# A change to a kernel

A Trainium2 kernel in raw Bass. Each change is traced through the code before it is run; then its result is given, and at the end why.

## The kernel

This version passes the check below. Parts that the changes do not touch are left out, as marked.

~~~python
import math
from collections import namedtuple
from contextlib import ExitStack, contextmanager
import numpy as np
import concourse.bass as bass
from concourse import mybir
P = 128
RING = 16
HALF = RING // 2
BUFS = 4
BATCH = 4
AHEAD = 1
# ... lines 13 to 41 left out
def tiles_of(stack, nc):
    def sbuf(name, shape, dtype=FP32):
        return stack.enter_context(nc.sbuf_tensor(f"{name}_{nc.next_id()}", shape, dtype))
    def psum(name, shape=(P, 512), dtype=FP32):
        return stack.enter_context(nc.psum_tensor(f"{name}_{nc.next_id()}", list(shape), dtype))
    return sbuf, psum
def aggregate(nc, g, table, features, weights, heads, first_pass, softmax=False):
    chunks = math.ceil(features / P)
    width = features // chunks
    share = features // heads
    with ExitStack() as stack:
        sbuf, psum = tiles_of(stack, nc)
# ... lines 54 to 62 left out
        sums = [psum(f"sums{n}") for n in range(BUFS)]
        gathered_names = [f"gathered{k}" for k in range(RING)]
        with phase(nc, "index_ready", "issued", "scaled", "onehot_ready", "summed", "added", "own",
# ... lines 66 to 68 left out
            def _(pool):
                def gather(i, k):
# ... lines 71 to 73 left out
                    pool.sem_inc(s.issued, 1)
# ... lines 75 to 85 left out
            def _(act):
                act.sem_inc(s.scaled, RING)
# ... lines 88 to 97 left out
                with act.Fori(0, g.tiles // RING) as i:
                    for k in range(RING):
# ... lines 100 to 104 left out
                        act.wait_ge(s.summed, i * RING + (k + 1))
                        for h in range(heads):
# ... lines 107 to 109 left out
                            last = nc.scalar.activation(scaled_rows[:, k % BUFS, part], rows[:, k, part],
                                                        ACT.Copy, scale=weight)
                        last.then_inc(s.scaled, 1)
# ... lines 113 to 121 left out
            def _(pe):
                pe.sem_inc(s.summed, BUFS)
                with pe.Fori(0, g.tiles // RING) as i:
                    for k in range(RING):
# ... lines 126 to 129 left out
                        for c in range(chunks):
                            last = nc.tensor.matmul(
# ... lines 132 to 134 left out
                        if softmax:
                            last = nc.tensor.matmul(
                                sums[b][0:heads, chunks * P:(chunks + 1) * P],
                                edge_weight[:, k // BATCH, k % BATCH, :], onehots[:, b, :], start=True, stop=True)
                        last.then_inc(s.summed, 1)
            @block.vector
            def _(dve):
# ... lines 142 to 144 left out
                def exponents(batch, tile, before, use):
                    slots = slice(batch * BATCH, (batch + 1) * BATCH)
# ... lines 147 to 149 left out
                    to, rest = exponent[:, batch, :, :], bound[:]
# ... lines 151 to 156 left out
                    nc.vector.scalar_tensor_tensor(to, to, 0.2, to, ALU.mult, ALU.max).then_inc(s.own, 1)
                    dve.wait_ge(s.own, before * 2 + 2)
                    nc.vector.tensor_tensor(to, to, rest, ALU.subtract).then_inc(s.exponent_ready, 1)
                if first_pass:
                    if softmax:
                        nc.vector.memset(g.z, 0.0)
                    nc.vector.memset(g.acc[0:width, 0:chunks, :], 0.0).then_inc(s.added, BUFS)
                else:
                    dve.sem_inc(s.added, BUFS)
# ... lines 166 to 169 left out
                with dve.Fori(0, g.tiles // RING) as i:
                    for k in range(RING):
# ... lines 172 to 184 left out
                        dve.wait_ge(s.summed, i * RING + (BUFS + k + 1))
                        dve.wait_ge(s.added, i * RING + (BUFS + k))
                        last = nc.vector.tensor_tensor(
# ... lines 188 to 190 left out
                        if softmax:
                            last = nc.vector.tensor_tensor(
                                g.z[:, window], g.z[:, window],
                                sums[k % BUFS][0:heads, chunks * P:(chunks + 1) * P], ALU.add)
                        last.then_inc(s.added, 1)
def scatter_by_source(nc, g, support, spare, histogram, first_pass):
    with ExitStack() as stack:
        sbuf, psum = tiles_of(stack, nc)
# ... lines 199 to 215 left out
        with phase(nc, "zeroed", "x_loaded0", "x_loaded1", "row_loaded0", "row_loaded1", "own", "index_ready",
# ... lines 217 to 221 left out
            def _(pool):
# ... lines 223 to 235 left out
                with pool.Fori(0, g.tiles // RING) as i:
                    for k in range(RING):
# ... lines 238 to 243 left out
                        pool.sem_inc(s.issued, 1)
# ... lines 245 to 253 left out
            def _(sync):
                with sync.Fori(0, g.tiles // RING) as i:
                    for h in range(2):
                        base = sync.value_load(g.half_base[0:1, bass.ds(i * 2 + h, 1)], min_val=0,
                                               max_val=(g.blocks - 1) * P)
                        sync.wait_ge(s.multiplied, i * RING + HALF * (h + 1))
# ... lines 260 to 270 left out
            def _(act):
                act.sem_inc(s.cross_copied, 2)
                act.sem_inc(s.rows_ready, 2)
                def copy_rows(i, k):
                    act.wait_ge(s.multiplied, i * RING + (RING + k + 1))
                    act.wait_ge(scattered[k % HALF], i * 32 + 16 * (k // HALF + 2))
                    nc.scalar.copy(rows[:, k % HALF, :], rows_bank[k % 2][:, 0:g.features]).then_inc(s.rows_ready, 1)
                with act.Fori(0, g.tiles // RING) as i:
                    for k in range(RING):
# ... lines 280 to 284 left out
                        nc.scalar.copy(cross[:, k % BUFS, :], cross_bank[k % 2][:, 0:P]).then_inc(s.cross_copied, 1)
# ... lines 286 to 289 left out
            def _(pe):
                pe.sem_inc(s.crossed, BUFS)
                pe.sem_inc(s.multiplied, RING)
                def multiply(i, k):
# ... lines 294 to 297 left out
                    nc.tensor.matmul(rows_bank[k % 2][:, 0:g.features], cross[:, k % BUFS, :],
                                     x_window[:, k // HALF, :], start=True, stop=True).then_inc(s.multiplied, 1)
# ... lines 300 to 316 left out
            def _(dve):
# ... lines 318 to 320 left out
                else:
                    dve.sem_inc(s.counted, 2)
                dve.sem_inc(s.matrices, RING)
                for slot in range(HALF):
                    dve.wait_ge(scattered[slot], 32)
                def index_half(i, h, ahead):
                    dve.wait_ge(row_loaded[h], i * 16 + 16 * (ahead + 1))
                    for k in range(HALF):
                        last = nc.vector.scalar_tensor_tensor(
# ... lines 330 to 332 left out
                    last.then_inc(s.own, 1)
# ... lines 334 to 384 left out
def aggregate_windows(nc, g, table, features, weights, heads, softmax=False):
    windows(nc, g, lambda first: aggregate(nc, g, table, features, weights, heads, first, softmax),
            (g.offset, g.base_float, g.base, g.offset_dram, g.base_float_dram, g.last_window))
def linker(engine, sem):
    count = [0]
    def link(instruction):
        count[0] += 1
        instruction.then_inc(sem, 1)
        engine.wait_ge(sem, count[0])
    link.count = count
# ... lines 395 to 401 left out
def set_up(nc, g, t):
    with ExitStack() as stack:
        sbuf, psum = tiles_of(stack, nc)
# ... lines 405 to 419 left out
        turned = psum("turned")
        groups = g.tiles // HALF
        hid = t.L3_gnn_mw2.shape[0]
        with phase(nc, "loaded", "x_loaded", "iota", "own", "relu", "added", "gated", "kept",
                   "turned", "wide", "stored") as (block, s):
            @block.sync
            def _(sync):
# ... lines 427 to 442 left out
                sync.wait_ge(s.kept, 1)
# ... lines 444 to 466 left out
            def _(pe):
                pe.wait_ge(s.kept, 1)
# ... lines 469 to 475 left out
            def _(dve):
# ... lines 477 to 508 left out
                nc.vector.tensor_reduce(small[:, 2:3], g.reset[:], AXX, ALU.min).then_inc(s.kept, 1)
# ... lines 510 to 527 left out
def degrees(nc, g, histogram):
    with ExitStack() as stack:
        sbuf, psum = tiles_of(stack, nc)
# ... lines 531 to 537 left out
        with phase(nc, "own", "counted", "turned", "rooted", "degree") as (block, s):
            @block.tensor
            def _(pe):
                pe.wait_ge(s.counted, 1)
                for b in range(g.blocks):
                    nc.tensor.matmul(values[:, b, :], histogram[:, b * P:(b + 1) * P],
                                     g.identity[0:3, 0:3], start=True, stop=True)
                    last = nc.tensor.matmul(ends[:, b, :], running[:, b * P:(b + 1) * P],
                                            g.identity[0:3, 0:3], start=True, stop=True)
                last.then_inc(s.turned, 1)
# ... lines 548 to 573 left out
def segmented_scan(nc, g, values, out, columns, largest):
# ... lines 575 to 577 left out
    with ExitStack() as stack:
        sbuf, psum = tiles_of(stack, nc)
# ... lines 580 to 582 left out
        turned = psum("turned")
        with phase(nc, "own", "ended", "turned", "carried", "returned") as (block, s):
# ... lines 585 to 593 left out
            def _(dve):
                link = linker(dve, s.own)
                nc.vector.memset(row[:, 0:1], start)
                for c in range(columns):
                    last = nc.vector.tensor_tensor_scan(out[:, :, c], first[:], values[:, :, c], start, op0, op1)
# ... lines 599 to 607 left out
def gather_logits(nc, g, table, heads, out):
    with ExitStack() as stack:
        sbuf, _ = tiles_of(stack, nc)
        rows = sbuf("rows", [P, RING, heads])
        index = sbuf("index", [P, RING], INT32)
        with phase(nc, "index_ready", "issued", "copied", "gathered0", "gathered1") as (block, s):
            gathered = [s.gathered0, s.gathered1]
            @block.gpsimd
            def _(pool):
                with pool.Fori(0, g.tiles // RING) as i:
                    for k in range(RING):
                        if k % HALF == 0:
                            pool.wait_ge(s.index_ready, i * 2 + (k // HALF + 1))
                            pool.sem_inc(s.issued, 1)
# ... lines 622 to 656 left out
def to_edges(nc, g, values, columns, scratch, spread, out):
# ... lines 658 to 668 left out
    segmented_scan(nc, g, spread, out, columns, False)
def attention_bound(nc, g, heads):
    with ExitStack() as stack:
        sbuf, psum = tiles_of(stack, nc)
# ... lines 673 to 677 left out
        turned = psum("turned")
# ... lines 679 to 745 left out
        aggregate_windows(nc, g, table, features, g.alpha, heads, softmax=True)
        normalisers(nc, g, heads)
def normalisers(nc, g, heads):
    banks, per_bank = 4, 4
    with ExitStack() as stack:
        _, psum = tiles_of(stack, nc)
        turned = [psum(f"turned{n}") for n in range(banks)]
        groups = [range(b, min(b + per_bank, g.blocks)) for b in range(0, g.blocks, per_bank)]
        with phase(nc, "turned", "added") as (block, s):
            @block.tensor
            def _(pe):
                for n, group in enumerate(groups):
                    if n >= banks:
                        pe.wait_ge(s.added, n - banks + 1)
                    for k, b in enumerate(group):
                        last = nc.tensor.matmul(turned[n % banks][0:heads, k * P:(k + 1) * P],
                                                g.alpha_self[:, b, 0:heads], g.identity[:], start=True, stop=True)
                    last.then_inc(s.turned, 1)
            @block.vector
            def _(dve):
                for n, group in enumerate(groups):
                    here = slice(group[0] * P, (group[-1] + 1) * P)
                    dve.wait_ge(s.turned, n + 1)
                    nc.vector.tensor_tensor(g.z[:, here], g.z[:, here], turned[n % banks][0:heads, 0:len(group) * P],
# ... lines 770 to 772 left out
def attention(nc, g, table, heads, scratch_sums, scratch_pair, scratch_one, scratch_planes):
    both = 2 * heads
    with ExitStack() as stack:
        sbuf, psum = tiles_of(stack, nc)
        logit = sbuf("logit", [P, g.tiles, heads])
        best = sbuf("best", [P, g.tiles, heads])
        whole, size = g.acc[:].rearrange("p c n -> p (c n)"), g.tiles * both
        spread = whole[:, 0:size].rearrange("p (i v) -> p i v", v=both)
        pair = whole[:, size:2 * size].rearrange("p (i v) -> p i v", v=both)
        node = sbuf("node", [P, g.blocks, heads])
        node_self = sbuf("node_self", [P, g.blocks, heads])
        node_pair = sbuf("node_pair", [P, g.blocks, both])
# ... lines 785 to 787 left out
        a_src, a_dst = g.self_logits[:, :, 0:heads], g.self_logits[:, :, heads:both]
        d_node, m_node = node_pair[:, :, 0:heads], node_pair[:, :, heads:both]
# ... lines 790 to 807 left out
        to_edges(nc, g, node_pair, both, scratch_pair, spread, pair)
        with phase(nc, "own", "logits", "exponents") as (block, s):
            @block.vector
            def _(dve):
# ... lines 812 to 814 left out
                nc.vector.tensor_tensor(logit[:], logit[:], pair[:, :, heads:both], ALU.subtract
# ... lines 816 to 834 left out
def lay_out_weights(nc, g, exponents, inverse, spare, heads, planes):
# ... lines 836 to 838 left out
    product = spare[:, 0:heads * g.tiles].rearrange("p (h i) -> p h i", h=heads)
    with ExitStack() as stack:
        sbuf, psum = tiles_of(stack, nc)
        by_tile = sbuf("by_tile", [rows, heads, groups, P])
        turned = [psum(f"turned{n}") for n in range(BUFS)]
        with phase(nc, "product", "stored", "loaded", "turned", "copied") as (block, s):
            jobs = [(h, n) for h in range(heads) for n in range(groups)]
            @block.sync
            def _(sync):
                sync.wait_ge(s.product, 1)
                for h in range(heads):
                    sync.dma_start(planes[h].rearrange("(p i) -> p i", p=P), product[:, h, :]).then_inc(s.stored, 16)
# ... lines 851 to 855 left out
            def _(pe):
                pe.wait_ge(s.loaded, 16 * heads)
                for n, (h, k) in enumerate(jobs):
                    if n >= BUFS:
                        pe.wait_ge(s.copied, n - BUFS + 1)
# ... lines 861 to 863 left out
            def _(dve):
                if inverse is None:
                    nc.vector.tensor_copy(product, exponents[:].rearrange("p i h -> p h i")).then_inc(s.product, 1)
                else:
                    nc.vector.tensor_tensor(product, exponents[:].rearrange("p i h -> p h i"),
                                            inverse.rearrange("p i h -> p h i"), ALU.mult).then_inc(s.product, 1)
                for n, (h, k) in enumerate(jobs):
                    dve.wait_ge(s.turned, n + 1)
                    nc.vector.tensor_copy(g.alpha[:, h, k * rows:(k + 1) * rows],
# ... lines 873 to 878 stand in the diff
    both = spec.own == "x"
    own_rows = spec.own is not None and not both
    turn = spec.own is not None and spec.finish != "last"
    residual = spec.finish in ("relu", "add", "weight_sum", "last")
    columns = spec.columns
# ... lines 884 to 889 stand in the diff
        return bass.ds(i * body + j, 1)
    with ExitStack() as stack:
# ... lines 892 to 915 stand in the diff
            loaded, stored = [s.loaded0, s.loaded1], [s.stored0, s.stored1]
            transfers = COPIES if both else 1
            if both or own_rows:
                @block.sync
                def _(sync):
                    with sync.Fori(0, g.blocks // body) as i:
                        for h in range(2):
                            sync.wait_ge(s.finished, i * body + (h + 1) * group)
                            for q in range(transfers):
                                table = spec.support[q] if both else spec.own
                                to = (support_rows[:, h, :, q, :] if both
                                      else rows[:, h * group:(h + 1) * group, :])
                                sync.dma_start(to, table[nodes(i, h * group, group), 0:spec.features]
                                               .rearrange("(b p) f -> p b f", p=P)).then_inc(loaded[h], 16)
            if not residual:
                @block.gpsimd
                def _(pool):
                    pool.sem_inc(s.out_free, body)
                    with pool.Fori(0, g.blocks // body) as i:
                        for h in range(2):
                            pool.wait_ge(s.finished, i * body + (body + (h + 1) * group))
                            pool.dma_start(
                                spec.store[nodes(i, h * group, group), :].rearrange("(b p) f -> p b f", p=P),
                                out[:, h * group:(h + 1) * group, 0:spec.stored_columns]
                            ).then_inc(stored[h], 16)
                        for h in range(2):
                            pool.wait_ge(stored[h], i * 16 + 16)
                            pool.sem_inc(s.out_free, group)
            def wait_loaded(engine, i, j):
                if j % group == 0:
# ... lines 946 to 955 stand in the diff
                                       ).then_inc(s.scaled, 1)
                    elif not turn:
                        act.wait_ge(s.multiplied, i * body + (j + 1))
                        nc.scalar.copy(aggregate_left[:, b, :, :], g.acc[0:width, 0:chunks, nodes(i, j)]
                                       ).then_inc(s.copied, 1)
                    elif spec.heads:
                        share = spec.features // spec.heads
                        wait_loaded(act, i, j)
                        act.wait_ge(s.turned, i * body + (j + 1))
                        for h in range(spec.heads):
                            part = slice(h * share, (h + 1) * share)
                            last = nc.scalar.activation(
                                own_scaled[:, b, part], rows[:, j, part], ACT.Copy,
# ... lines 969 to 983 stand in the diff
                            last = nc.scalar.activation(left[:, b, c, :], sums[:, b, c, :],
# ... lines 985 to 1001 stand in the diff
                        pe.wait_ge(s.scaled, i * body + (j + 1))
                    else:
                        wait_loaded(pe, i, j)
                    if both:
                        pe.wait_ge(s.left_ready, i * body + (j + 1))
                    else:
                        pe.wait_ge(s.summed, i * body + (j + 1))
                    for c in range(chunks):
                        part = slice(c * width, (c + 1) * width)
                        if both:
                            source = x_rows[:, b, part]
                        else:
                            source = own_scaled[:, b, part] if spec.heads else rows[:, j, part]
                        last = nc.tensor.matmul(turned[b][0:width, c * P:(c + 1) * P], source,
                                                g.identity[:], start=True, stop=True)
                    if spec.heads:
                        for c in range(chunks):
                            last = nc.tensor.matmul(turned[b][:, (chunks + c) * P:(chunks + c + 1) * P],
                                                    selector[:, c, :], g.z[:, nodes(i, j)],
# ... lines 1021 to 1040 stand in the diff
                                                    aggregate_left[:, b, c, :], g.identity[:],
                                                    start=True, stop=True)
                    else:
                        factors = []
                        if turn:
                            factors += [(left[:, b, c, :], spec.factor[0], c) for c in range(chunks)]
                        if both or not turn:
                            factors += [(aggregate_left[:, b, c, :], spec.factor[-1], c)
                                        for c in range(chunks)]
                        for n, (lhs, matrix, c) in enumerate(factors):
                            last = nc.tensor.matmul(product[b][:, 0:columns], lhs, matrix[:, c, 0:columns],
                                                    start=(n == 0), stop=(n == len(factors) - 1))
                    last.then_inc(s.multiplied, 1)
# ... lines 1054 to 1063 stand in the diff
                if spec.heads:
                    share, per_chunk = spec.features // spec.heads, width * spec.heads // spec.features
                    nc.vector.memset(selector[:], 0.0).then_inc(s.selector_zeroed, 1)
                    dve.wait_ge(s.selector_zeroed, 1)
                    for c in range(chunks):
                        own_heads = g.identity[0:spec.heads, c * per_chunk:(c + 1) * per_chunk]
                        last = nc.vector.tensor_copy(
                            selector[:, c, 0:width].rearrange("h (a v) -> h a v", a=per_chunk),
# ... lines 1072 to 1081 stand in the diff
                        nc.vector.tensor_tensor(two_sums[:, b, :, :], here[:, 0:2, :], here[:, 2:4, :], ALU.add
                                                ).then_inc(s.pairs_added, 1)
                        dve.wait_ge(s.pairs_added, i * body + (j + 1))
                        dve.wait_ge(s.multiplied, i * body + (j + 1))
# ... lines 1086 to 1092 stand in the diff
                                                    view(turned[b]), ALU.add).then_inc(s.own_added, 1)
# ... lines 1094 to 1100 stand in the diff
                                                    view(turned[b]), ALU.add).then_inc(s.summed, 1)
                with dve.Fori(0, g.blocks // body) as i:
                    done = [0]
                    def link(instruction):
# ... lines 1105 to 1118 stand in the diff
                                link(nc.vector.tensor_tensor(to, got, spec.bias[:], ALU.add))
                                link(nc.vector.scalar_tensor_tensor(x, to, 0.0, x, ALU.max, ALU.add))
                            elif spec.finish == "add":
                                link(nc.vector.tensor_tensor(to, got, spec.bias[:], ALU.add))
                                link(nc.vector.tensor_tensor(x, x, to, ALU.add))
                            elif spec.finish == "weight_sum":
                                link(nc.vector.scalar_tensor_tensor(to, spec.bias[:], g.weight_sum[:, blk(i, j)],
                                                                    got, ALU.mult, ALU.add))
                                link(nc.vector.tensor_tensor(x, x, to, ALU.add))
                            else:
                                link(nc.vector.tensor_tensor(to, got, rows[:, j, :], ALU.add))
                                link(nc.vector.scalar_tensor_tensor(x, to, g.root_degree[:, blk(i, j)], x,
                                                                    ALU.mult, ALU.add))
                            dve.sem_inc(s.issued, 1)
                            nc.vector.bn_stats(g.stats[:, blk(i, j), :].rearrange("p a v -> p (a v)"), x
                                               ).then_inc(s.finished, 1)
                            continue
                        if j % group == 0:
                            dve.wait_ge(s.out_free, i * body + (j + group))
                        if spec.finish == "scale":
                            link(nc.vector.scalar_tensor_tensor(to, got, g.root_degree[:, blk(i, j)],
                                                                spec.bias[:], ALU.mult, ALU.add))
                            nc.vector.tensor_scalar(to, to, g.root_degree[:, blk(i, j)], None, ALU.mult
                                                    ).then_inc(s.finished, 1)
                        else:
                            n = 2 * spec.stored_columns - columns
                            nc.vector.tensor_copy(
                                g.self_logits[:, blk(i, j), 0:columns - n].rearrange("p a v -> p (a v)"), got[:, n:])
                            n = spec.stored_columns
                            nc.vector.tensor_copy(to[:, 0:n], got[:, 0:n]).then_inc(s.finished, 1)
def project(nc, g, spec):
    chunks = g.features // P
    columns = spec.columns
# ... lines 1152 to 1157 stand in the diff
        return bass.ds(i * body + j, 1)
# ... lines 1159 to 1173 stand in the diff
            @block.sync
            def _(sync):
                if not product_of:
                    for n, (dram, tile, b) in enumerate(spec.norm_stores):
                        sync.wait_ge(s.normed, b)
                        sync.dma_start(dram, tile).then_inc(stored[0], 16)
                    sync.wait_ge(stored[0], 16 * len(spec.norm_stores))
                    return
# ... lines 1182 to 1188 stand in the diff
                    for h in range(2):
                        sync.wait_ge(stored[h], i * 16 + 16)
                        sync.sem_inc(s.out_free, group)
            @block.scalar
            def _(act):
                act.wait_ge(s.variance_ready, 1)
# ... lines 1195 to 1238 stand in the diff
            @block.vector
            def _(dve):
                link = linker(dve, s.own)
                mean_even, mean_odd = g.stats[:, :, 1], g.stats[:, :, 4]
                link(nc.vector.tensor_tensor(mean[:], mean_even, mean_odd, ALU.add))
                link(nc.vector.tensor_scalar(mean[:], mean[:], 0.5, None, ALU.mult))
                link(nc.vector.tensor_tensor(spread[:], mean_even, mean_odd, ALU.subtract))
                link(nc.vector.scalar_tensor_tensor(spread[:], spread[:], 0.25, spread[:], ALU.mult, ALU.mult))
                link(nc.vector.tensor_tensor(variance[:], g.stats[:, :, 2], g.stats[:, :, 5], ALU.add))
                link(nc.vector.scalar_tensor_tensor(variance[:], variance[:], 1.0 / g.features, spread[:],
                                                    ALU.mult, ALU.add))
                link(nc.vector.tensor_scalar(variance[:], variance[:], 1e-5, None, ALU.add))
# ... lines 1251 to 1275 stand in the diff
                            nc.vector.tensor_scalar(to, to, g.root_degree[:, blk(i, j)], None, ALU.mult
                                                    ).then_inc(s.finished, 1)
                        else:
                            n = 2 * spec.stored_columns - columns
                            nc.vector.tensor_copy(
                                g.self_logits[:, blk(i, j), 0:columns - n].rearrange("p a v -> p (a v)"), got[:, n:])
                            n = spec.stored_columns
                            nc.vector.tensor_copy(to[:, 0:n], got[:, 0:n]).then_inc(s.finished, 1)
# ... lines 1284 to 1294 left out
def attention_factor(nc, factor, weight, att_src, att_dst, stack):
    heads, share = att_src.shape
    n = heads * share
    sbuf, _ = tiles_of(stack, nc)
    with ExitStack() as inner:
        sbuf, _ = tiles_of(inner, nc)
        att = sbuf("att", [P, 2, n])
        each = sbuf("each", [P, 2, n])
        with phase(nc, "own", "loaded") as (block, s):
# ... lines 1304 to 1310 left out
            def _(dve):
                link = linker(dve, s.own)
                dve.wait_ge(s.loaded, 48)
                for c in range(2):
                    for k in range(2):
                        link(nc.vector.tensor_tensor(each[:, c, :], factor[:, c, 0:n], att[:, k, :], ALU.mult))
                        link(nc.vector.tensor_reduce(factor[:, c, n + k * heads:n + (k + 1) * heads],
                                                     each[:, c, :].rearrange("p (h v) -> p h v", h=heads),
                                                     AXX, ALU.add))
def build_program(nc, t, output):
    nodes, features, edges = t.nodes, t.x.shape[1], t.edges
    tiles, blocks = sizes(nodes, edges)
    g = Graph()
    g.nodes, g.features, g.tiles, g.blocks = nodes, features, tiles, blocks
    padded, slots = blocks * P, tiles * P
    heads, hidden = t.L1_gnn_att_src1.shape
# ... lines 1327 to 1340 left out
    scratch = {n: dram(f"scratch{n}", [slots, n]) for n in (2 * heads, heads, 2, 1)}
    segment = {n: dram(f"segment{n}", [slots, n]) for n in (heads, 1)}
    planes = dram("planes", [heads, slots])
    with ExitStack() as stack:
        sbuf, _ = tiles_of(stack, nc)
# ... lines 1346 to 1358 left out
        g.earlier = sbuf("earlier", [P, P])
        g.keep = sbuf("keep", [P, tiles])
# ... lines 1361 to 1380 left out
        def spec(**fields):
            base = dict(features=features, own=None, heads=0, factor=None, feature_bias=None, rectify=False,
                        columns=features, bias=None, store=None, stored_columns=features)
# ... lines 1384 to 1409 left out
        with inner as held:
            factor = part("factor", [P, 2, features + 2 * heads])
            attention_factor(nc, factor, t.L1_gnn_W1, t.L1_gnn_att_src1, t.L1_gnn_att_dst1, held)
            project(nc, g, spec(factor=factor, columns=features + 2 * heads, store=rows1,
# ... lines 1414 to 1417 left out
        with inner as held:
# ... lines 1419 to 1424 left out
            combine(nc, g, spec(own=rows1, heads=heads, factor=[factor], feature_bias=bias, rectify=True,
                                columns=hidden + 2, store=rows2, stored_columns=hidden + 1, finish="logits"))
# ... lines 1427 to 1440 left out
        project(nc, g, spec(finish="norm", norm_stores=norm_store))
# ... lines 1442 to 1449 left out
        with inner:
# ... lines 1451 to 1460 left out
            combine(nc, g, spec(own=gcn[2], finish="last"))
# ... lines 1462 to 1466 left out
        project(nc, g, spec(finish="norm", norm_stores=out_stores))
def zero_scratch(nc, g, scratch):
    with ExitStack() as stack:
        sbuf, _ = tiles_of(stack, nc)
# ... lines 1471 to 1498 left out
    before = np.concatenate([np.full(1, -1, dst.dtype), dst[:-1]])
# ... lines 1500 to 1502 left out
    arrays.update(x=x, src_flat=src.reshape(1, -1), src_tile=by_tile(src), src_chunk=src.reshape(P, tiles), dst_tile=by_tile(dst),
                  dst_chunk=dst.reshape(P, tiles), before_chunk=before.reshape(P, tiles),
                  weight_tile=by_tile(pad(inputs["edge_weight"], 0)),
                  attr_tile=by_tile(pad(inputs["edge_weight1"], 0)))
# ... lines 1507 to 1514 left out
    t.update(nodes=inputs["x"].shape[0], edges=inputs["src"].shape[0])
# ... lines 1516 to 1519 left out
~~~

## The check

Each version is built for the chip and then run in the instruction-level simulator with its race detector on. The run must end, and the outputs must be finite and agree with the reference within bounds. A version can fail by a data race, a semaphore race, a deadlock, NaN or inf, wrong values, a read of memory that it has not written, or a refusal by the build. The simulator fills memory that was never written with NaN and refuses most reads of bytes that still belong to an earlier tile.

## Change 1, to the kernel above

~~~diff
--- before.py
+++ after.py
@@ -873,6 +873,13 @@
                                           turned[n % BUFS][:, 0:rows]).then_inc(s.copied, 1)
 def steps(blocks):
     return max(n for n in range(2, 12, 2) if blocks % n == 0)
+def ring_of(body):
+    depth = max(2, body // 2)
+    return depth, min(2, depth - 1)
+def slots_in_psum(psum, count, columns):
+    each = 512 // columns
+    banks = [psum(f"slots{n}") for n in range(math.ceil(count / each))]
+    return [banks[n // each][:, n % each * columns:(n % each + 1) * columns] for n in range(count)]
 def combine(nc, g, spec):
     chunks = math.ceil(spec.features / P)
     width = spec.features // chunks
@@ -884,6 +891,7 @@
     chain_length = {"relu": 2, "add": 2, "weight_sum": 2, "last": 2, "scale": 1, "logits": 0}[spec.finish]
     body = steps(g.blocks)
     group = body // 2
+    depth, ahead = ring_of(body)
     def nodes(i, j, count=1):
         return bass.ds(i * (body * P) + j * P, count * P)
     def blk(i, j):
@@ -892,24 +900,28 @@
         sbuf, psum = tiles_of(stack, nc)
         if both:
             support_rows = sbuf("support_rows", [P, 2, group, COPIES, spec.features])
-            two_sums = sbuf("two_sums", [P, 2, 2, spec.features])
-            support_sum = sbuf("support_sum", [P, 2, spec.features])
-            support_bank = [psum(f"support_bank{n}") for n in range(2)]
-            x_rows = sbuf("x_rows", [P, 2, spec.features])
+            two_sums = sbuf("two_sums", [P, depth, 2, spec.features])
+            support_sum = sbuf("support_sum", [P, depth, spec.features])
+            x_rows = sbuf("x_rows", [P, depth, spec.features])
         if own_rows:
             rows = sbuf("rows", [P, body, spec.features])
         if spec.heads:
-            own_scaled = sbuf("own_scaled", [P, 2, spec.features])
-            unscaled = sbuf("unscaled", [width, 2, chunks, P])
+            own_scaled = sbuf("own_scaled", [P, depth, spec.features])
+            unscaled = sbuf("unscaled", [width, depth, chunks, P])
             selector = sbuf("selector", [spec.heads, chunks, P])
-        sums = sbuf("sums", [width, 2, chunks, P])
-        left = sbuf("left", [width, 2, chunks, P])
-        aggregate_left = sbuf("aggregate_left", [width, 2, chunks, P])
+        if turn and not both:
+            sums = sbuf("sums", [width, depth, chunks, P])
+        if turn:
+            left = sbuf("left", [width, depth, chunks, P])
+        if both or not turn:
+            aggregate_left = sbuf("aggregate_left", [width, depth, chunks, P])
         out = sbuf("out", [P, body, columns])
-        turned = [psum(f"turned{n}") for n in range(2)]
-        product = [psum(f"product{n}") for n in range(2)]
+        turned = slots_in_psum(psum, depth, chunks * P * (2 if spec.heads or both else 1))
+        product = slots_in_psum(psum, depth, columns)
         def view(tile):
             return tile[0:width, 0:chunks * P].rearrange("p (c n) -> p c n", c=chunks)
+        def second_view(tile):
+            return tile[0:width, chunks * P:2 * chunks * P].rearrange("p (c n) -> p c n", c=chunks)
         with phase(nc, "own", "issued", "loaded0", "loaded1", "scaled", "copied", "turned", "summed", "left_ready",
                    "pairs_added", "selector_zeroed", "selector_ready", "own_added", "support_summed", "support_turned", "multiplied", "finished", "out_free",
                    "stored0", "stored1") as (block, s):
@@ -946,10 +958,10 @@
                     engine.wait_ge(loaded[j // group], i * (16 * transfers) + 16 * transfers)
             @block.scalar
             def _(act):
-                act.sem_inc(s.left_ready, 2)
-                act.sem_inc(s.copied, 2)
+                act.sem_inc(s.left_ready, depth)
+                act.sem_inc(s.copied, depth)
                 def first_stage(i, j):
-                    b = j % 2
+                    b = j % depth
                     if both:
                         act.wait_ge(s.turned, i * body + (j + 1))
                         nc.scalar.copy(x_rows[:, b, :], g.x[:, blk(i, j), :].rearrange("p a f -> p (a f)")
@@ -969,15 +981,15 @@
                                 scale=g.alpha_self[:, blk(i, j), h:h + 1].rearrange("p a b -> p (a b)"))
                         last.then_inc(s.scaled, 1)
                 def second_stage(i, j):
-                    b = j % 2
+                    b = j % depth
                     if both:
-                        act.wait_ge(s.turned, i * body + (j + 3))
+                        act.wait_ge(s.turned, i * body + (j + 1 + depth))
                         act.wait_ge(s.multiplied, i * body + (j + 1))
                         nc.scalar.copy(left[:, b, :, :], view(turned[b])).then_inc(s.left_ready, 1)
                         act.wait_ge(s.support_turned, i * body + (j + 1))
-                        nc.scalar.copy(aggregate_left[:, b, :, :], view(support_bank[b])).then_inc(s.copied, 1)
+                        nc.scalar.copy(aggregate_left[:, b, :, :], second_view(turned[b])).then_inc(s.copied, 1)
                     elif turn:
-                        act.wait_ge(s.summed, i * body + (j + 3))
+                        act.wait_ge(s.summed, i * body + (j + 1 + depth))
                         act.wait_ge(s.multiplied, i * body + (j + 1))
                         for c in range(chunks):
                             bias = spec.feature_bias[:, c:c + 1] if spec.feature_bias is not None else 0.0
@@ -985,17 +997,18 @@
                                                         ACT.Relu if spec.rectify else ACT.Identity, bias=bias)
                         last.then_inc(s.left_ready, 1)
                 with act.Fori(0, g.blocks // body) as i:
-                    first_stage(i, 0)
+                    for j in range(ahead):
+                        first_stage(i, j)
                     for j in range(body):
-                        if j + 1 < body:
-                            first_stage(i, j + 1)
+                        if j + ahead < body:
+                            first_stage(i, j + ahead)
                         second_stage(i, j)
             @block.tensor
             def _(pe):
-                pe.sem_inc(s.turned, 2)
-                pe.sem_inc(s.multiplied, 2)
+                pe.sem_inc(s.turned, depth)
+                pe.sem_inc(s.multiplied, depth)
                 def turn_rows(i, j):
-                    b = j % 2
+                    b = j % depth
                     if not turn:
                         return
                     if spec.heads or both:
@@ -1021,20 +1034,20 @@
                                                     start=True, stop=True)
                     last.then_inc(s.turned, 1)
                     if both:
-                        pe.wait_ge(s.support_summed, i * body + (j + 3))
+                        pe.wait_ge(s.support_summed, i * body + (j + 1 + depth))
                         pe.wait_ge(s.copied, i * body + (j + 1))
                         for c in range(chunks):
-                            last = nc.tensor.matmul(support_bank[b][:, c * P:(c + 1) * P],
+                            last = nc.tensor.matmul(turned[b][:, (chunks + c) * P:(chunks + c + 1) * P],
                                                     support_sum[:, b, c * P:(c + 1) * P], g.identity[:],
                                                     start=True, stop=True)
                         last.then_inc(s.support_turned, 1)
                 def multiply(i, j):
-                    b = j % 2
+                    b = j % depth
                     if turn:
-                        pe.wait_ge(s.left_ready, i * body + (j + 3))
+                        pe.wait_ge(s.left_ready, i * body + (j + 1 + depth))
                     if both or not turn:
-                        pe.wait_ge(s.copied, i * body + (j + 3))
-                    pe.wait_ge(s.finished, i * body + (body + j - 1))
+                        pe.wait_ge(s.copied, i * body + (j + 1 + depth))
+                    pe.wait_ge(s.finished, i * body + (body + j + 1 - depth))
                     if spec.finish == "last":
                         for c in range(chunks):
                             last = nc.tensor.matmul(product[b][:, c * P:(c + 1) * P],
@@ -1054,10 +1067,11 @@
                 if spec.heads:
                     pe.wait_ge(s.selector_ready, 1)
                 with pe.Fori(0, g.blocks // body) as i:
-                    turn_rows(i, 0)
+                    for j in range(ahead):
+                        turn_rows(i, j)
                     for j in range(body):
-                        if j + 1 < body:
-                            turn_rows(i, j + 1)
+                        if j + ahead < body:
+                            turn_rows(i, j + ahead)
                         multiply(i, j)
             @block.vector
             def _(dve):
@@ -1072,10 +1086,10 @@
                             own_heads.unsqueeze(2).to_broadcast([spec.heads, per_chunk, share]))
                     last.then_inc(s.selector_ready, 1)
                 dve.sem_inc(s.finished, body)
-                dve.sem_inc(s.summed, 2)
-                dve.sem_inc(s.support_summed, 2)
+                dve.sem_inc(s.summed, depth)
+                dve.sem_inc(s.support_summed, depth)
                 def add_own(i, j):
-                    b = j % 2
+                    b = j % depth
                     if both:
                         wait_loaded(dve, i, j)
                         here = support_rows[:, j // group, j % group, :, :]
@@ -1086,7 +1100,7 @@
                         nc.vector.tensor_tensor(support_sum[:, b, :], two_sums[:, b, 0, :], two_sums[:, b, 1, :],
                                                 ALU.add).then_inc(s.support_summed, 1)
                     elif turn:
-                        dve.wait_ge(s.turned, i * body + (j + 3))
+                        dve.wait_ge(s.turned, i * body + (j + 1 + depth))
                         dve.wait_ge(s.left_ready, i * body + (j + 1))
                         if spec.heads:
                             nc.vector.tensor_tensor(unscaled[:, b, :, :], g.acc[0:width, 0:chunks, nodes(i, j)],
@@ -1094,7 +1108,7 @@
                             dve.wait_ge(s.own_added, i * body + (j + 1))
                             nc.vector.tensor_tensor(
                                 sums[:, b, :, :], unscaled[:, b, :, :],
-                                turned[b][0:width, chunks * P:2 * chunks * P].rearrange("p (c n) -> p c n", c=chunks),
+                                second_view(turned[b]),
                                 ALU.mult).then_inc(s.summed, 1)
                         else:
                             nc.vector.tensor_tensor(sums[:, b, :, :], g.acc[0:width, 0:chunks, nodes(i, j)],
@@ -1105,14 +1119,15 @@
                         done[0] += 1
                         instruction.then_inc(s.own, 1)
                         dve.wait_ge(s.own, i * (body * chain_length) + done[0])
-                    add_own(i, 0)
+                    for j in range(ahead):
+                        add_own(i, j)
                     for j in range(body):
-                        if j + 1 < body:
-                            add_own(i, j + 1)
+                        if j + ahead < body:
+                            add_own(i, j + ahead)
                         if spec.finish == "last":
                             wait_loaded(dve, i, j)
-                        dve.wait_ge(s.multiplied, i * body + (j + 3))
-                        got, to = product[j % 2][:, 0:columns], out[:, j, :]
+                        dve.wait_ge(s.multiplied, i * body + (j + 1 + depth))
+                        got, to = product[j % depth][:, 0:columns], out[:, j, :]
                         x = g.x[:, blk(i, j), :].rearrange("p a f -> p (a f)")
                         if residual:
                             if spec.finish == "relu":
@@ -1152,6 +1167,8 @@
     product_of = spec.finish != "norm"
     body = steps(g.blocks)
     group = body // 2
+    depth, ahead = ring_of(body)
+    further = min(ahead + 1, depth - 1)
     def nodes(i, j, count=1):
         return bass.ds(i * (body * P) + j * P, count * P)
     def blk(i, j):
@@ -1159,15 +1176,15 @@
     with ExitStack() as stack:
         sbuf, psum = tiles_of(stack, nc)
         if product_of:
-            left = sbuf("left", [P, 2, chunks, P])
-            normal = sbuf("normal", [P, 2, g.features])
+            left = sbuf("left", [P, depth, chunks, P])
+            normal = sbuf("normal", [P, depth, g.features])
             out = sbuf("out", [P, body, columns])
         mean = sbuf("mean", [P, g.blocks])
         variance = sbuf("variance", [P, g.blocks])
         spread = sbuf("spread", [P, g.blocks])
         root = sbuf("root", [P, g.blocks])
-        turned = [psum(f"turned{n}") for n in range(2)]
-        product = [psum(f"product{n}") for n in range(2)]
+        turned = slots_in_psum(psum, depth, chunks * P)
+        product = slots_in_psum(psum, depth, columns)
         with phase(nc, "own", "variance_ready", "root_ready", "normed", "kept", "turned", "left_ready",
                    "multiplied", "biased", "finished", "out_free", "stored0", "stored1") as (block, s):
             stored = [s.stored0, s.stored1]
@@ -1182,7 +1199,7 @@
                 sync.sem_inc(s.out_free, body)
                 with sync.Fori(0, g.blocks // body) as i:
                     for h in range(2):
-                        sync.wait_ge(s.finished, i * body + ((h + 1) * group + 2))
+                        sync.wait_ge(s.finished, i * body + ((h + 1) * group + depth))
                         sync.dma_start(
                             spec.store[nodes(i, h * group, group), :].rearrange("(b p) f -> p b f", p=P),
                             out[:, h * group:(h + 1) * group, 0:spec.stored_columns]).then_inc(stored[h], 16)
@@ -1195,44 +1212,46 @@
                 nc.scalar.activation(root[:], variance[:], ACT.Sqrt).then_inc(s.root_ready, 1)
                 if not product_of:
                     return
-                act.sem_inc(s.left_ready, 2)
-                act.sem_inc(s.kept, 2)
+                act.sem_inc(s.left_ready, depth)
+                act.sem_inc(s.kept, depth)
                 def keep(i, j):
                     act.wait_ge(s.normed, i * body + (j + 1))
-                    nc.scalar.copy(g.x[:, blk(i, j), :].rearrange("p a f -> p (a f)"), normal[:, j % 2, :]
+                    nc.scalar.copy(g.x[:, blk(i, j), :].rearrange("p a f -> p (a f)"), normal[:, j % depth, :]
                                    ).then_inc(s.kept, 1)
                 with act.Fori(0, g.blocks // body) as i:
-                    keep(i, 0)
+                    for j in range(ahead):
+                        keep(i, j)
                     for j in range(body):
-                        if j + 1 < body:
-                            keep(i, j + 1)
-                        act.wait_ge(s.turned, i * body + (j + 3))
+                        if j + ahead < body:
+                            keep(i, j + ahead)
+                        act.wait_ge(s.turned, i * body + (j + 1 + depth))
                         act.wait_ge(s.multiplied, i * body + (j + 1))
-                        nc.scalar.copy(left[:, j % 2, :, :],
-                                       turned[j % 2][:, 0:chunks * P].rearrange("p (c n) -> p c n", c=chunks)
+                        nc.scalar.copy(left[:, j % depth, :, :],
+                                       turned[j % depth][:, 0:chunks * P].rearrange("p (c n) -> p c n", c=chunks)
                                        ).then_inc(s.left_ready, 1)
             if product_of:
                 @block.tensor
                 def _(pe):
-                    pe.sem_inc(s.turned, 2)
-                    pe.sem_inc(s.multiplied, 2)
+                    pe.sem_inc(s.turned, depth)
+                    pe.sem_inc(s.multiplied, depth)
                     def turn_rows(i, j):
                         pe.wait_ge(s.normed, i * body + (j + 1))
                         pe.wait_ge(s.left_ready, i * body + (j + 1))
                         for c in range(chunks):
-                            last = nc.tensor.matmul(turned[j % 2][:, c * P:(c + 1) * P],
-                                                    normal[:, j % 2, c * P:(c + 1) * P],
+                            last = nc.tensor.matmul(turned[j % depth][:, c * P:(c + 1) * P],
+                                                    normal[:, j % depth, c * P:(c + 1) * P],
                                                     g.identity[:], start=True, stop=True)
                         last.then_inc(s.turned, 1)
                     with pe.Fori(0, g.blocks // body) as i:
-                        turn_rows(i, 0)
+                        for j in range(ahead):
+                            turn_rows(i, j)
                         for j in range(body):
-                            if j + 1 < body:
-                                turn_rows(i, j + 1)
-                            pe.wait_ge(s.left_ready, i * body + (j + 3))
+                            if j + ahead < body:
+                                turn_rows(i, j + ahead)
+                            pe.wait_ge(s.left_ready, i * body + (j + 1 + depth))
                             pe.wait_ge(s.finished, i * body + (j + 1))
                             for c in range(chunks):
-                                last = nc.tensor.matmul(product[j % 2][:, 0:columns], left[:, j % 2, c, :],
+                                last = nc.tensor.matmul(product[j % depth][:, 0:columns], left[:, j % depth, c, :],
                                                         spec.factor[:, c, 0:columns],
                                                         start=(c == 0), stop=(c == chunks - 1))
                             last.then_inc(s.multiplied, 1)
@@ -1251,25 +1270,26 @@
                 dve.sem_inc(s.variance_ready, 1)
                 dve.wait_ge(s.root_ready, 1)
                 inverse_root(nc, link, variance, root, spread)
-                dve.sem_inc(s.finished, 2)
+                dve.sem_inc(s.finished, depth)
                 def normalise(i, j):
                     x = g.x[:, blk(i, j), :].rearrange("p a f -> p (a f)")
                     if product_of:
                         dve.wait_ge(s.kept, i * body + (j + 1))
                         dve.wait_ge(s.turned, i * body + (j + 1))
-                    nc.vector.tensor_scalar(normal[:, j % 2, :] if product_of else x, x, mean[:, blk(i, j)],
+                    nc.vector.tensor_scalar(normal[:, j % depth, :] if product_of else x, x, mean[:, blk(i, j)],
                                             root[:, blk(i, j)], ALU.subtract, ALU.mult).then_inc(s.normed, 1)
                 with dve.Fori(0, g.blocks // body) as i:
-                    normalise(i, 0)
+                    for j in range(further):
+                        normalise(i, j)
                     for j in range(body):
-                        if j + 1 < body:
-                            normalise(i, j + 1)
+                        if j + further < body:
+                            normalise(i, j + further)
                         if not product_of:
                             continue
-                        dve.wait_ge(s.multiplied, i * body + (j + 3))
+                        dve.wait_ge(s.multiplied, i * body + (j + 1 + depth))
                         if j % group == 0:
                             dve.wait_ge(s.out_free, i * body + (j + group))
-                        got, to = product[j % 2][:, 0:columns], out[:, j, :]
+                        got, to = product[j % depth][:, 0:columns], out[:, j, :]
                         if spec.finish == "scale":
                             nc.vector.tensor_tensor(to, got, spec.bias[:], ALU.add).then_inc(s.biased, 1)
                             dve.wait_ge(s.biased, i * body + (j + 1))
~~~

### Trace

1. Hunks in order.
- New `ring_of(body)`: `depth = max(2, body // 2)`, `ahead = min(2, depth - 1)`. New `slots_in_psum`: `each = 512 // columns` slots are packed per PSUM bank.
- `combine`: takes `depth, ahead`.
- `combine` buffers: SBUF rings go from 2 to `depth`. `support_bank` is removed. `sums`, `left` and `aggregate_left` become conditional. `turned` and `product` come from `slots_in_psum`. New `second_view`.
- ACT: initial `left_ready` and `copied` become `depth`; `b = j % depth`; waits `j + 3` become `j + 1 + depth`; the `aggregate_left` copy reads `second_view(turned[b])`; lookahead is `ahead`.
- PE: initial `turned` and `multiplied` become `depth`; support matmuls write the second half of `turned[b]`; the `finished` wait becomes `body + j + 1 - depth`; lookahead.
- DVE: initial `summed` and `support_summed` become `depth`; waits; `product[j % depth]`; lookahead.
- `project`: `depth`, `ahead`, `further`; rings `left` and `normal`; `turned` and `product` from `slots_in_psum`; the sync `finished` wait gains `+ depth`; ACT, PE and DVE counts and lookaheads change.

2. Sizes. The values of `g.blocks` and `features` are left out. `body` is even, from 2 to 10. Bodies 2, 4, 6, 8, 10 give depth 2, 2, 3, 4, 5 and ahead 1, 1, 2, 2, 2. In every case `depth` divides `body`, so `j % depth` continues correctly across trips of `Fori`. `attention_factor` loops `for c in range(2)` over `factor` of shape `[P, 2, features + 2 * heads]`, and `project` has `chunks = g.features // P`. This points to features = 256 and chunks = 2.

3. PSUM layout in the first `project` call (`columns=features + 2 * heads`), with features = 256.
- `turned`: columns 2·128 = 256, `each` = 2. Slots 0 and 1 are columns 0:256 and 256:512 of one bank, on all 128 partitions.
- `product`: columns 256 + 2·heads exceed 256, so `each` = 1, one bank per slot.
- Depth 5 needs 3 + 5 = 8 banks, which fits if nothing else holds PSUM.
- With features = 128, `each` would be 4 and slots 0 and 1 would still share a bank.
The old code gave each slot a whole bank through `psum(f"turned{n}")`.

4. Counts in `project`, with depth D.
- PE `turn_rows(j)` waits `left_ready >= i*body + j + 1`. The initial value is D, so this needs the ACT copy of block j − D, the last reader of slot j % D.
- ACT waits `turned >= j + 1 + D`, which is the turn of block j, and `multiplied >= j + 1`, which is the multiply of block j − D, the last reader of `left[:, j % D]`.
- The PE multiply waits `left_ready >= j + 1 + D` (copy j) and `finished >= j + 1` (finish of j − D).
- Sync waits `finished >= (h+1)*group + D`, which matches the initial D.
At the level of addresses each slot is ordered.

5. Deadlock in `project`? Take D = 4, ahead 2, further 3, body 8.
- DVE issues normalise 0, 1, 2. At j = 0 it issues normalise 3 (waits `kept >= 4`, `turned >= 4`, both met by the initial 4), then waits `multiplied >= 5`.
- PE turns 0, 1, 2, and multiply 0 needs copy 0. ACT runs keep 0, 1, 2 (needing `normed >= 3`, met) and then copy 0.
- At j = 1, normalise 4 needs `kept >= 5` and `turned >= 5`, that is keep 0 and turn 0, both done.
- At j = 7 no lookahead is issued, and trip 1 starts with normalise 8, needing keep 4.
For D = 2, ahead = further = 1, which is the old schedule. No cycle appears.

6. Does a bank in `project` see two engines at once? Run D = 2, block 0.
- PE issues `turn_rows(0, 0)` into columns 0:256 and raises `turned` to 3.
- It goes on to `turn_rows(0, 1)`, which waits only `normed >= 2` and `left_ready >= 2`. The second is met by the initial 2. The matmuls write columns 256:512 of the same bank.
- ACT passes `keep(0)` and `keep(1)` (`normed >= 2`), then `turned >= 3` and `multiplied >= 1`, and runs `nc.scalar.copy(left[:, 0], turned[0][:, 0:chunks * P]...)`.
- That read waits on turn 0 only. Turn 1 waits on no ACT copy.
So the TensorE write to slot 1 and the ScalarE read of slot 0 are unordered, in one bank and on the same quadrants. For D = 4 or 5 the same holds: turn 1 waits `left_ready >= 2`, met by the initial D, and copy 0 waits `turned >= 1 + D`. The Trainium skill, "PSUM — Partial Sum Buffer", states that two engines on one bank × quadrant collide even on disjoint columns, and that PSUM must be guarded by bank rather than by address. This is a bank conflict on the first trip, for every depth.

7. Written-bits. A `start=True` matmul clears the written bits of its whole bank on the quadrants it writes. Each `turned` matmul is a single group with start and stop, so it overwrites and loses nothing. A `product` group (`start=(c == 0)`) is issued as consecutive matmuls, and the same page says matmuls start and complete in program order. No other group starts inside it, even where two product slots share a bank. Values are not spoiled this way.

8. `product` sharing a bank. With `columns=features` = 256, `each` = 2. PE multiply j + 1 waits for the finish of block j + 1 − D only, while DVE reads `product[j % depth]` for block j. For j = 0, slots 0 and 1 share a bank and nothing orders the two accesses. This is a second conflict of the same kind, met in later calls.

9. `combine` with `both`. `turned` has 512 columns, one bank per slot. PE writes the first half and raises `turned`. It then waits `support_summed >= j + 1 + D` and `copied >= j + 1` and writes `turned[b][:, (chunks + c) * P:...]`. ACT reads `view(turned[b])` after `turned >= j + 1 + D`. The PE waits do not include `left_ready` for block j, so the support write into the second half is unordered with the ACT read of the first half. Formerly `support_bank` was a separate bank. This is a third conflict.

10. `combine` remaining checks.
- The `finished` wait `body + j + 1 - depth` with initial `body` means the finish of block j − D. At D = 2 it equals the old `body + j - 1`.
- Conditional buffers: `sums` is used under `elif turn` (not both), `left` under `both` or `turn`, and `aggregate_left` under `both or not turn`. `both` implies `turn` unless the finish is "last", and the printed "last" call has `own=gcn[2]`.
- Bank total: with `both` and columns 256, D = 5 gives 5 + 3 = 8 banks. With heads and columns `hidden + 2`, a value above 256 would need 2D banks, 10 at D = 5, which is too many. `hidden` and `blocks` are left out, so this total cannot be formed.
- SBUF growth is some KiB per ring, and the base total is also left out.

11. Weighing. Semaphore counts and slot reuse are consistent, and no deadlock was found. The unordered same-bank accesses of steps 6, 8 and 9 follow from printed lines for any size, and step 6 comes at the first `project` call. A refusal for PSUM or SBUF space would come earlier, but it depends on unseen sizes and is only possible. The forecast is a data race, a PSUM bank conflict between the TensorE write of `turned[1]` and the ScalarE read of `turned[0]`.

Verdict before the run: it fails with a data race (chance of passing: 14 in 100).

### Result

The version failed with a data race.

~~~text
PsumBankConflict: PSUM bank conflict (core 0): PE WRITE(slots0_3018) and the earlier Activation READ(slots0_3018) both use PSUM bank 0, partitions 0-31, and nothing orders them: the earlier instruction is Activation instruction #1680 and engine PE is only synchronized with Activation instructions through #1677.
Prior Instruction I-3129 : ACT TensorCopy wait:S[multiplied_3041]>=R[Activation_tmp_3095] out=[dt.float32@left_3015_set:[[1280, 128], [1, 256]]] in=[dt.float32@slots0_3018_set:[[512, 128], [1, 256]]]  update:S[left_ready_3034]++1
Current Instruction I-3278 :  PE Matmult wait:S[copied_3031]>=R[PE_tmp_3268] out=[dt.float32@slots0_3018_set+256:[[512, 128], [1, 128]]] in=[dt.float32@identity_68_set:[[128, 128], [1, 128]], dt.float32@support_sum_3013_set:[[1280, 128], [1, 128]]] start_tensor_calc=True stop_tensor_calc=True tile_size=(128, 128) tile_position=(0, 0) 
~~~

## Trying a fix

Step 9 found this: the ACT copy into `left_3015` reads columns 0:256 of `slots0_3018`, while the PE support matmul writes from column 256 of bank 0, waiting only on `copied`. Reuse needs the same bank guard; steps 6 and 8 name the packed `turned` and `product` slots.

~~~diff
--- before.py
+++ after.py
@@ -878,7 +878,5 @@
     return depth, min(2, depth - 1)
 def slots_in_psum(psum, count, columns):
-    each = 512 // columns
-    banks = [psum(f"slots{n}") for n in range(math.ceil(count / each))]
-    return [banks[n // each][:, n % each * columns:(n % each + 1) * columns] for n in range(count)]
+    return [psum(f"slots{n}")[:, 0:columns] for n in range(count)]
 def combine(nc, g, spec):
     chunks = math.ceil(spec.features / P)
@@ -918,5 +916,5 @@
         out = sbuf("out", [P, body, columns])
         turned = slots_in_psum(psum, depth, chunks * P * (2 if spec.heads or both else 1))
-        product = slots_in_psum(psum, depth, columns)
+        product = slots_in_psum(psum, 2, columns)
         def view(tile):
             return tile[0:width, 0:chunks * P].rearrange("p (c n) -> p c n", c=chunks)
@@ -986,6 +984,6 @@
                         act.wait_ge(s.turned, i * body + (j + 1 + depth))
                         act.wait_ge(s.multiplied, i * body + (j + 1))
+                        act.wait_ge(s.support_turned, i * body + (j + 1))
                         nc.scalar.copy(left[:, b, :, :], view(turned[b])).then_inc(s.left_ready, 1)
-                        act.wait_ge(s.support_turned, i * body + (j + 1))
                         nc.scalar.copy(aggregate_left[:, b, :, :], second_view(turned[b])).then_inc(s.copied, 1)
                     elif turn:
@@ -1018,4 +1016,5 @@
                     if both:
                         pe.wait_ge(s.left_ready, i * body + (j + 1))
+                        pe.wait_ge(s.copied, i * body + (j + 1))
                     else:
                         pe.wait_ge(s.summed, i * body + (j + 1))
@@ -1036,5 +1035,4 @@
                     if both:
                         pe.wait_ge(s.support_summed, i * body + (j + 1 + depth))
-                        pe.wait_ge(s.copied, i * body + (j + 1))
                         for c in range(chunks):
                             last = nc.tensor.matmul(turned[b][:, (chunks + c) * P:(chunks + c + 1) * P],
@@ -1048,8 +1046,8 @@
                     if both or not turn:
                         pe.wait_ge(s.copied, i * body + (j + 1 + depth))
-                    pe.wait_ge(s.finished, i * body + (body + j + 1 - depth))
+                    pe.wait_ge(s.finished, i * body + (body + j - 1))
                     if spec.finish == "last":
                         for c in range(chunks):
-                            last = nc.tensor.matmul(product[b][:, c * P:(c + 1) * P],
+                            last = nc.tensor.matmul(product[j % 2][:, c * P:(c + 1) * P],
                                                     aggregate_left[:, b, c, :], g.identity[:],
                                                     start=True, stop=True)
@@ -1062,5 +1060,5 @@
                                         for c in range(chunks)]
                         for n, (lhs, matrix, c) in enumerate(factors):
-                            last = nc.tensor.matmul(product[b][:, 0:columns], lhs, matrix[:, c, 0:columns],
+                            last = nc.tensor.matmul(product[j % 2][:, 0:columns], lhs, matrix[:, c, 0:columns],
                                                     start=(n == 0), stop=(n == len(factors) - 1))
                     last.then_inc(s.multiplied, 1)
@@ -1128,5 +1126,5 @@
                             wait_loaded(dve, i, j)
                         dve.wait_ge(s.multiplied, i * body + (j + 1 + depth))
-                        got, to = product[j % depth][:, 0:columns], out[:, j, :]
+                        got, to = product[j % 2][:, 0:columns], out[:, j, :]
                         x = g.x[:, blk(i, j), :].rearrange("p a f -> p (a f)")
                         if residual:
@@ -1185,5 +1183,5 @@
         root = sbuf("root", [P, g.blocks])
         turned = slots_in_psum(psum, depth, chunks * P)
-        product = slots_in_psum(psum, depth, columns)
+        product = slots_in_psum(psum, 2, columns)
         with phase(nc, "own", "variance_ready", "root_ready", "normed", "kept", "turned", "left_ready",
                    "multiplied", "biased", "finished", "out_free", "stored0", "stored1") as (block, s):
@@ -1250,7 +1248,7 @@
                                 turn_rows(i, j + ahead)
                             pe.wait_ge(s.left_ready, i * body + (j + 1 + depth))
-                            pe.wait_ge(s.finished, i * body + (j + 1))
+                            pe.wait_ge(s.finished, i * body + (j + depth - 1))
                             for c in range(chunks):
-                                last = nc.tensor.matmul(product[j % depth][:, 0:columns], left[:, j % depth, c, :],
+                                last = nc.tensor.matmul(product[j % 2][:, 0:columns], left[:, j % depth, c, :],
                                                         spec.factor[:, c, 0:columns],
                                                         start=(c == 0), stop=(c == chunks - 1))
@@ -1290,5 +1288,5 @@
                         if j % group == 0:
                             dve.wait_ge(s.out_free, i * body + (j + group))
-                        got, to = product[j % depth][:, 0:columns], out[:, j, :]
+                        got, to = product[j % 2][:, 0:columns], out[:, j, :]
                         if spec.finish == "scale":
                             nc.vector.tensor_tensor(to, got, spec.bias[:], ALU.add).then_inc(s.biased, 1)
~~~

ACT now reads `turned[b]` only after both PE halves, and PE refills it only after both copies. Every slot owns a bank: at depth 5, five for `turned` plus two for `product` make 7 of 8. Both `finished` waits now require block j - 2, matching two product slots; 2 divides every body. Lookahead still precedes each needed finish, so no cycle appears. The remaining risk is a left-out line that relies on the old product depth. Chance of passing: 88 in 100.

The patched version passed the check.

The run confirms the repair as a whole; the patched version was not run on a chip, and no run tested the `product` hunks alone. It is a cure. "waiting only on `copied`" is false: PE also waits on `support_summed`. "Reuse needs the same bank guard" is met already by `multiply`, so the moved wait is redundant. Given up: the `left` copy's overlap with the support write, packed slots, and `product` slots beyond two.

## Why change 1 failed

The rule comes from the Trainium skill, "PSUM — Partial Sum Buffer": two engines on one bank × quadrant collide even on disjoint columns. On a chip, an overlap in time raises `PSUM_COLLISION` and can give the reader wrong data. Before the change, `support_bank` kept the support matmuls in a separate bank.

The later wait on `support_turned` stood between the two ACT copies, too late for the first. `multiply` of block j already waits on `copied >= j + 1 + depth` before PE issues `turn_rows` of block j + depth.

The trace in hindsight. The final step named the wrong pair; step 9 held the reported cause, ranked third. Step 11 is false in "TensorE write of `turned[1]` and the ScalarE read of `turned[0]`": both accesses are in one slot of `combine`. That ranking guessed the call order across left-out lines. The conflicts of steps 6 and 8 follow from the code (not run); the patched version lacks them. Step 11 overstates them with "for any size": two slots share a bank only where a slot has at most 256 columns, so that `each` is at least 2. The stride 1280 = 5·2·128 fits depth 5 and step 2's inferred 256 features. The failing version was built and reached the simulator, which settles step 10's space doubts.

To carry over. When a change folds two PSUM tiles into halves or slots of one bank, list every engine access to that bank and check that each cross-engine pair that shares a quadrant of it is ordered, within a block and across laps. Waits that were enough per address may not be enough per bank × quadrant.
